# A change to a kernel

A Trainium2 kernel in raw Bass. Each change is traced through the code before it is run; then its result is given, and at the end why.

## The inputs

From the reference program:

~~~python
kernel_name = 'mk_metaformer_d1_conv_nchw256_r2_66d7ad'
_drawn_inputs = setup_inputs
def setup_inputs(seed: int=0):
    np.random.seed(seed)
    _w = jnp.asarray
    def _rec_inputs():
        import jax
        import jax.numpy as jnp
        _gk = jax.random.key(seed)
        x = -0.000125 + 0.9999 * jax.random.normal(jax.random.fold_in(_gk, 1), (32, 128, 32, 32), jnp.float32)
        return x
    x = _rec_inputs()
    def _L0_conv_setup():
        import jax, jax.numpy as jnp
        from jax import lax
        import numpy as np
        K = 3
        PAD = 1
        STRIDE = 1
        key = jax.random.key(seed)
        ks = jax.random.split(key, 6)
        b, c, h, w = (32, 128, 32, 32)
        dim = 128
        x = jax.random.normal(ks[0], (b, c, h, w), dtype=jnp.float32)
        w1 = jax.random.normal(ks[1], (dim * K * K, dim), dtype=jnp.float32) * 0.02
        b1 = jax.random.normal(ks[2], (dim * K * K,), dtype=jnp.float32) * 0.02
        w2 = jax.random.normal(ks[3], (dim * K * K, dim), dtype=jnp.float32) * 0.02
        b2 = jax.random.normal(ks[4], (dim * K * K,), dtype=jnp.float32) * 0.02
        bias = jnp.zeros((dim,), dtype=jnp.float32)
        return {'x': x, 'w1': w1, 'b1': b1, 'w2': w2, 'b2': b2, 'bias': bias}
    _L0_conv_all = _L0_conv_setup()
    _L0_conv_in = {k: v for k, v in _L0_conv_all.items() if k in ('w1', 'b1', 'w2', 'b2', 'bias')}
    del _L0_conv_all
    def _L0_ffn_setup():
        import jax, jax.numpy as jnp
        import numpy as np
        TOP_K = 2
        key = jax.random.key(seed)
        ks = jax.random.split(key, 4)
        B, L, D, H, E = (8, 2048, 128, 512, 8)
        s = 0.02
        return {'x': jax.random.normal(ks[0], (B, L, D), jnp.float32), 'Wg': jax.random.normal(ks[1], (D, E), jnp.float32) * s, 'bg': jnp.zeros((E,), jnp.float32), 'W1': jax.random.normal(ks[2], (E, D, H), jnp.float32) * s, 'b1': jnp.zeros((E, H), jnp.float32), 'W2': jax.random.normal(ks[3], (E, H, D), jnp.float32) * s, 'b2': jnp.zeros((E, D), jnp.float32)}
    _L0_ffn_all = _L0_ffn_setup()
    _L0_ffn_in = {k: v for k, v in _L0_ffn_all.items() if k in ('Wg', 'bg', 'W1', 'b1', 'W2', 'b2')}
    del _L0_ffn_all
    return {'x': x, 'L0_conv_w1': _L0_conv_in['w1'], 'L0_conv_b1': _L0_conv_in['b1'], 'L0_conv_w2': _L0_conv_in['w2'], 'L0_conv_b2': _L0_conv_in['b2'], 'L0_conv_bias': _L0_conv_in['bias'], 'L0_ffn_Wg': _L0_ffn_in['Wg'], 'L0_ffn_bg': _L0_ffn_in['bg'], 'L0_ffn_W1': _L0_ffn_in['W1'], 'L0_ffn_b1': _L0_ffn_in['b1'], 'L0_ffn_W2': _L0_ffn_in['W2'], 'L0_ffn_b2': _L0_ffn_in['b2']}
def setup_inputs(seed=0):
    import zlib
    import numpy as np
    out = dict(_drawn_inputs(seed))
    spreads = {'L0_conv_bias': (0.0, 0.33),
     'L0_ffn_bg': (0.0, 0.741),
     'L0_ffn_b1': (0.0, 0.8),
     'L0_ffn_b2': (0.0, 0.467)}
    factors = {'L0_ffn_Wg': 3.31, 'L0_ffn_W1': 6.1, 'L0_ffn_W2': 5.562}
    for name, (base, spread) in spreads.items():
        noise = np.random.default_rng([zlib.crc32(name.encode()), seed]).standard_normal(out[name].shape)
        drawn = base * np.exp(spread * noise) if base else spread * noise
        out[name] = jnp.asarray(drawn.astype(out[name].dtype))
    for name, factor in factors.items():
        out[name] = (out[name] * factor).astype(out[name].dtype)
    return out
~~~

## The kernel

This version passes the check below. Parts that the changes do not touch are left out, as marked.

~~~python
from contextlib import ExitStack
import concourse.bass as bass
from concourse import mybir
ALU = mybir.AluOpType
ACT = mybir.ActivationFunctionType
AX_X = mybir.AxisListType.X
F32 = mybir.dt.float32
F16 = mybir.dt.float16
BF16 = mybir.dt.bfloat16
I32 = mybir.dt.int32
U32 = mybir.dt.uint32
P = 128
# ... lines 13 to 18 left out
WSCALE = 64.0
class Chain:
    def __init__(self, eng, sem, per_round):
        self.eng, self.sem, self.per_round, self.base, self.n = eng, sem, per_round, 0, 0
# ... lines 23 to 26 left out
    def mark(self, ins):
        self.n += 1
        ins.then_inc(self.sem, 1)
    def wait(self):
        self.eng.wait_ge(self.sem, self.base + self.n)
# ... lines 32 to 36 left out
def conv_moe_block(nc, x, conv_w1, conv_b1, conv_w2, conv_b2, conv_bias, Wg, bg, W1, b1, W2, b2, out):
    NIMG, C, HH, WW = x.shape
    PIX = HH * WW
    NBLK = PIX // P
    NTOK = NIMG * PIX
    E, D, H = W1.shape
    HS = H // P
# ... lines 44 to 52 left out
    G = E + 1
# ... lines 54 to 56 left out
    NPAIR = E * (E - 1) // 2
    UP_A = 2
    NUP = UP_A * (2 * E - UP_A - 1) // 2
    NREG = max(NUP, NPAIR - NUP)
    T = 2 * P
    TB = T // P
    CAP = NTOK + 2 * T
# ... lines 64 to 74 left out
    O_1H, O_1L, O_2, O_B2 = 0, H, 2 * H, 4 * H
    EW = 4 * H + D
    RING = 12
# ... lines 78 to 86 left out
    with ExitStack() as ctx:
# ... lines 88 to 91 left out
        def sem(name):
            return ctx.enter_context(nc.semaphore(name))
        ones = sb("ones", [P, P])
        mean_w = sb("mean_w", [P, P])
        centre_w = sb("centre_w", [P, P])
        ident = sb("ident", [P, P])
# ... lines 98 to 107 left out
        stage = sb("stage", [P, E * H])
        wall = sb("wall", [P, E * EW], F16)
        wall_e = wall[:, :].rearrange("p (e w) -> p e w", w=EW)
        w2_e = wall_e[:, :, O_2:O_B2].rearrange("p e (s t d) -> p e s t d", s=HS, t=2)
        stage_1 = stage[:, :].rearrange("p (e h) -> p e h", e=E)
        stage_2 = stage[:, :].rearrange("p (e s d) -> p e s d", e=E, s=HS)
        b1r = sb("b1r", [E, H])
        b1n = sb("b1n", [E, H])
        b2st = sb("b2st", [P, E * D])
        b2_e = wall_e[:, :, O_B2:EW]
        b2low = sb("b2low", [P, E * D], F16)
# ... lines 119 to 127 left out
        psA = psum("psA", 1024)
        psV = psum("psV", 1024)
        psT = psum("psT", 1024)
        psG = psum("psG", 512)
        psR = psum("psR", 512)
        R_CNT, R_TAP = NB2 * NPAIR, (NB2 + 1) * NPAIR
        assert R_TAP + 4 * TAPS <= 512 and NB2 * G <= 512
        psVar, psConv = psV[:, 0:HALF], psV[:, HALF:2 * HALF]
        s_load = sem("weights_loaded")
        s_stage = sem("stage_loaded")
        s_const = sem("constants_made")
        s_ones, s_centre = sem("ones_made"), sem("centre_w_made")
# ... lines 140 to 146 stand in the diff
        s_setup_dve = sem("setup_dve")
        x_in = [sem(f"x_in{j}") for j in range(4)]
        xc_ready, sq_ready, var_ready, ln_ready, sd_ready = map(sem, ("xc_ready", "sq_ready", "var_ready", "ln_ready", "sd_ready"))
        l_ready, sum_ready = sem("l_ready"), sem("sum_ready")
        tap_ready, z_ready, ez_ready, taps_ready, diag_ready, conv_ready = map(
            sem, ("tap_ready", "z_ready", "ez_ready", "taps_ready", "diag_ready", "conv_ready"))
        cv_ready, x_used, x1_ready = map(sem, ("cv_ready", "x_used", "x1_ready"))
        tok_ready, stat_ready, ssq_ready, tln_ready, rstd_ready, kept = map(
            sem, ("tok_ready", "stat_ready", "ssq_ready", "tln_ready", "rstd_ready", "kept"))
        lg_ready, gap_ready, e2_ready, pairs_ready, rank_ready, idx_ready = map(
            sem, ("lg_ready", "gap_ready", "e2_ready", "pairs_ready", "rank_ready", "idx_ready"))
        rank_read, routed_ready = sem("rank_read"), sem("routed_ready")
        rows_out = [sem(f"rows_out{j}") for j in range(6)]
        ch_tap, ch_win, ch4, chb = map(sem, ("dve_tap_logits", "dve_window", "dve_s4", "dve_b"))
        tab_ready, tab_turned, tab_in, padded = map(sem, ("tab_ready", "tab_turned", "tab_in", "padded"))
        row_in = [sem(f"row_in{r}") for r in range(RING)]
        y_out = [sem(f"y_out{r}") for r in range(RING)]
        xn_done, row_seen = sem("xn_done"), sem("row_seen")
        xT_ready, xh_done, xl_done, h_ready, g_done, hi_dve, hi_act, lo_done, y_ready, ya_done, yt_done = map(
            sem, ("xT_ready", "xh_done", "xl_done", "h_ready", "g_done", "hi_dve", "hi_act", "lo_done", "y_ready",
                  "ya_done", "yt_done"))
        ye_in = [sem(f"ye_in{j}") for j in range(4)]
        yT_ready, o_ready = sem("yT_ready"), sem("o_ready")
        o_out = [sem(f"o_out{j}") for j in range(4)]
        yq_in = [sem(f"yq_in{c}") for c in range(4)]
        oq_out = [sem(f"oq_out{c}") for c in range(4)]
        oq_done = sem("oq_done")
# ... lines 174 to 211 left out
        xn = [sb(f"xn{q}", [P, TB, D]) for q in range(4)]
# ... lines 213 to 217 left out
        ya = [sb(f"ya{q}", [P, TB, 2 * D]) for q in range(4)]
        yt = [sb(f"yt{r}", [P, TB, D]) for r in range(RING)]
        yq = [sb(f"yq{c}", [P, 2, D]) for c in range(4)]
        oq = [sb(f"oq{c}", [P, QTR]) for c in range(4)]
        ye = [sb(f"ye{j}", [P, NBLK, D]) for j in range(4)]
# ... lines 223 to 226 left out
        spread = lambda t: t[:, :].unsqueeze(2).broadcast_to([P, NB2, E])
        per_blk = lambda t, n: t[:, :].unsqueeze(1).broadcast_to([P, NB2, n])
        FIRST, LAST = 6, NU - 2
        class Step:
# ... lines 231 to 236 stand in the diff
                return per * 2 * self.t + (per * (self.r - (stage - 1)) + more)
            def turns(self, stage):
                return self.t + (self.r - (stage - 1)) // 2
            def next(self):
# ... lines 241 to 243 left out
            def last(self, stage):
                return self.fixed and 2 * self.t + self.r - (stage - 1) == NU - 1
            def row_slot(self, stage):
                return 2 if self.last(stage) else self.slot(stage)
        def run_steps(eng, step):
            for s in range(FIRST):
                step(Step(s // 2, s % 2))
            with eng.Fori(FIRST // 2, LAST // 2, 1) as t:
                for r in range(2):
                    step(Step(t, r))
            for s in range(LAST, NU + 3):
# ... lines 255 to 261 stand in the diff
                first = eng.value_load(base_i[0:1, k:k + 1], min_val=k * CAP, max_val=k * CAP + NTOK)
            elif k < NPAIR:
                top = (k - NUP + 1) * CAP - 1
                first = eng.value_load(base_i[0:1, k:k + 1], min_val=top - NTOK, max_val=top) - (T - 1)
            else:
                first = NREG * CAP
            eng.dma_start(rows_dram[bass.ds(first, T), :].rearrange("(p b) f -> p b f", b=TB), pad_rows[:, :, :]).then_inc(padded, 16)
        block = ctx.enter_context(nc.Block())
        @block.sync
        def _(sp):
            for free in oq_out:
                sp.sem_inc(free, 16)
            sp.sem_inc(oq_done, 2)
            def load(n, q):
                sp.dma_start(xb[q][:, :], x_v[n] if isinstance(n, int) else x_v[bass.ds(n, 1)].rearrange("a c m -> (a c) m")).then_inc(x_in[q], 16)
            load(0, 0)
            for dst, src in (
# ... lines 279 to 283 left out
                (wg[:, :], Wg), (bgrow[:, :], row(bg, E)),
                (b1r[:, :], b1),
            ):
# ... lines 287 to 299 stand in the diff
                    load(4 * t + j + 4, j)
            sp.wait_ge(tab_ready, 1)
            for k in range(NPAIR // 2 + 1):
                pad(sp, k)
            sp.wait_ge(tab_in, 1)
            for j, turns in enumerate((NU // 2, NU // 2, NU // 2 - 1, NU // 2 - 1, 1, 1)):
                sp.wait_ge(rows_out[j], 16 * NBLK * turns)
            sp.wait_ge(padded, 16 * (NPAIR + 1))
            def load_rows(first, r):
                sp.dma_start(rt[r][:, :, :], rows_dram[bass.ds(first, T), :].rearrange("(p b) f -> p b f", b=TB)).then_inc(row_in[r], 16)
            def load_quarter(c, n):
                sp.dma_start(yq[c][:, :, :], y_img[bass.ds(n, 1), :, 2 * c:2 * c + 2, :].rearrange("a p b d -> (a p) b d")).then_inc(yq_in[c], 16)
            def store_quarter(c, n):
                sp.dma_start(out_v[bass.ds(n, 1), :, c * QTR:(c + 1) * QTR].rearrange("a c m -> (a c) m"), oq[c][:, :]).then_inc(oq_out[c], 16)
            def load_image(n):
                j = n % 4
                sp.dma_start(ye[j][:, :, :], y_img[n]).then_inc(ye_in[j], 16)
            def turnover(j, r, t):
                if not isinstance(j, int) or j < NT:
                    first = sp.value_load(tab[0:1, j:j + 1] if isinstance(j, int) else tab[0:1, bass.ds(j, 1)], min_val=0, max_val=NREG * CAP)
                sp.wait_ge(y_out[r], 16 * TB * t)
                if not isinstance(j, int) or j < NT:
                    load_rows(first, r)
                lag = Q_SP + 6
                c, n = (r - lag) % 4, 3 * t + (r - lag) // 4
                if not isinstance(j, int) or 0 <= j - lag < NQ:
                    sp.wait_ge(oq_done, j - lag + 3)
                    store_quarter(c, n)
                c, n = (r - Q_SP) % 4, 3 * t + (r - Q_SP) // 4
                if not isinstance(j, int) or 0 <= j - Q_SP < NQ:
                    if not isinstance(j, int) or j - Q_SP >= 4:
                        sp.wait_ge(xT_ready, j - Q_SP + Q_PE)
                    load_quarter(c, n)
            for r in range(RING):
                first = sp.value_load(tab[0:1, r:r + 1], min_val=0, max_val=NREG * CAP)
                load_rows(first, r)
            with sp.Fori(1, Q_SP // RING, 1) as t:
                for r in range(RING):
                    first = sp.value_load(tab[0:1, bass.ds(RING * t + r, 1)], min_val=0, max_val=NREG * CAP)
                    sp.wait_ge(y_out[r], 16 * TB * t)
# ... lines 340 to 352 left out
            for j in range(4):
                sp.wait_ge(o_out[j], 16)
                sp.wait_ge(oq_out[j], 16 + 16 * (NQ // 4))
        @block.gpsimd
        def _(pool):
# ... lines 358 to 402 left out
            def normalise(j, r, t):
# ... lines 404 to 408 left out
                for b in range(TB):
                    last = gp.tensor_scalar(xn[q][:, b, :], rt[r % RING][:, b, 0:D], rt[r % RING][:, b, RSTD:RSTD + 1],
                                            rt[r % RING][:, b, NMR:NMR + 1], ALU.mult, ALU.add)
                last.then_inc(xn_done, 1)
            def finish(j, r):
                pool.wait_ge(ya_done, 2 * j + 2)
                gp.tensor_tensor(yt[r][:, :, :], ya[r % 4][:, :, 0:D], ya[r % 4][:, :, D:2 * D], ALU.add).then_inc(yt_done, 1)
                pool.reg_alu(tiles, tiles, 1, ALU.add)
# ... lines 417 to 435 left out
        def _(act):
            sc_ = nc.scalar
            act.wait_ge(s_ones, 1)
            sc_.add_instruction(mybir.InstLoadActFuncSet(name=nc.get_next_instruction_name(), act_func_set_id=EXP_LN_TABLES, ins=[], outs=[]))
            def high_taps(n):
                act.wait_ge(s_setup_pe, n + 1)
                sc_.activation(cwT[:, n // 3, 3 * (n % 3):3 * (n % 3) + 3, 0, :], psT[:, (n % 2) * HALF:(n % 2) * HALF + 3 * P].rearrange("p (k c) -> p k c", c=P),
                               ACT.Copy, scale=(2 * (n // 3) - 1) * WSCALE).then_inc(s_setup_act, 1)
            def gate_bias():
                act.wait_ge(s_setup_pe, 7)
# ... lines 446 to 457 stand in the diff
                    act.wait_ge(sum_ready, st_.count(1, 2, k))
                sc_.activation(sq[:, :], psA[:, :], ACT.Square).then_inc(sq_ready, 1)
            def inv_std(st_, k, h):
# ... lines 461 to 463 left out
                sc_.activation(lnv[:, cols], psVar, ACT.Ln, bias=eps_c[:, :]).then_inc(ln_ready, 1)
                act.wait_ge(ln_ready, n)
                if not st_.fixed or st_.t + st_.r + k > 0:
                    act.wait_ge(l_ready, st_.count(1, 2, k))
                sc_.activation(sd[:, cols], lnv[:, cols], ACT.Exp, scale=-0.5).then_inc(sd_ready, 1)
            def sum_up(st_, k):
                act.wait_ge(l_ready, st_.count(1, 2, k + 1))
                sc_.activation(img(sq), inner(2 * st_.slot(1) + k), ACT.Copy, scale=1.0 / PIX, accum_out=pooled[st_.slot(1)][:, 0, k:k + 1]).then_inc(sum_ready, 1)
            def diagonals(st_, k):
                act.wait_ge(taps_ready, st_.count(2, 1, 1))
                if not st_.fixed or 2 * st_.t + st_.r > 1:
                    act.wait_ge(conv_ready, st_.count(2, 4, 2 * k - 2))
                for m, tap in enumerate(taps_pe[k]):
                    last = sc_.activation(diag[k][:, m, :], ident[:, :], ACT.Copy, scale=taps[st_.slot(2)][:, tap, k:k + 1])
                last.then_inc(diag_ready, 1)
            def take(st_, k, h):
                act.wait_ge(conv_ready, st_.count(2, 4, 2 * k + h + 1))
                if not st_.fixed or 2 * st_.t + st_.r > 1:
                    act.wait_ge(x_used, st_.count(2, 2, k - 1))
                sc_.activation(cv[k][:, h * HALF:(h + 1) * HALF], psConv, ACT.Identity, bias=conv_b[:, :], scale=1.0).then_inc(cv_ready, 1)
            def token_std(st_, k):
                n = st_.count(3, 2, k + 1)
                act.wait_ge(tok_ready, n)
                if not st_.fixed or st_.count(3, 1, 0) > 0:
                    act.wait_ge(lg_ready, st_.count(3, 1, 0))
                sc_.activation(negm[st_.slot(3)][:, k * NBLK:(k + 1) * NBLK], psG[:, 0:NB2 * G].rearrange("p (b g) -> p b g", g=G)[:, k * NBLK:(k + 1) * NBLK, E],
                               ACT.Copy, scale=-1.0).then_inc(stat_ready, 1)
                act.wait_ge(stat_ready, n)
                for b in range(NBLK):
                    last = sc_.activation(spent[:, b * P:(b + 1) * P], psT[:, b * P:(b + 1) * P], ACT.Square, bias=negm[st_.slot(3)][:, k * NBLK + b:k * NBLK + b + 1],
# ... lines 494 to 496 left out
                sc_.activation(tln[:, :], ssq[:, :], ACT.Ln, bias=eps_t[:, :], scale=1.0 / D).then_inc(tln_ready, 1)
                act.wait_ge(tln_ready, n)
                sc_.activation(rstd[st_.slot(3)][:, k * NBLK:(k + 1) * NBLK], tln[:, :], ACT.Exp, scale=-0.5).then_inc(rstd_ready, 1)
            def keep(st_, k):
                p = st_.row_slot(3)
                if not st_.fixed or (st_.turns(3) > 0 and not st_.last(3)):
                    act.wait_ge(rows_out[2 * p + k], 16 * NBLK * st_.turns(3))
                blks = slice(k * NBLK, (k + 1) * NBLK)
                sc_.activation(rows[p][:, blks, 0:D], psT[:, :].rearrange("p (b d) -> p b d", d=D), ACT.Copy, scale=0.5)
                act.wait_ge(rstd_ready, st_.count(3, 2, k + 1))
                sc_.activation(rows[p][:, blks, RSTD], rstd[st_.slot(3)][:, blks], ACT.Copy, scale=2.0).then_inc(kept, 1)
            def step(st_):
                if st_.first:
# ... lines 510 to 515 stand in the diff
                    if k == 1 and st_.on(4):
                        act.wait_ge(gap_ready, st_.count(4, 1, 1))
                        sc_.activation(e2[:, :, :], gaps[:, :, :], ACT.Exp).then_inc(e2_ready, 1)
                    if st_.on(1):
                        inv_std(st_, k, 0)
                    if st_.first and k == 0:
                        for n in range(2, 4):
# ... lines 523 to 538 stand in the diff
                        sum_up(st_, k)
                    if st_.on(3):
                        token_std(st_, k)
# ... lines 542 to 556 stand in the diff
            run_steps(act, step)
# ... lines 558 to 566 stand in the diff
                    act.wait_ge(h_ready, 4 * j - 12)
                sc_.activation(xh[r % 4][:, :], psA[:, 512 * (r % 2):512 * (r % 2) + T], ACT.Copy).then_inc(xh_done, 1)
            def out_quarter(j, r):
                c, m = r % 4, j - Q_PE
                act.wait_ge(xT_ready, j + 4)
                act.wait_ge(oq_out[c], 4 * j - 4 * c - 4 * Q_PE + 16)
                sc_.activation(oq[c][:, :], psA[:, 512 * ((r + 3) % 2) + T:512 * ((r + 3) % 2) + T + QTR], ACT.Copy).then_inc(oq_done, 1)
            def gelu(j, side, r):
                q = r % 2
                for n in range(2):
# ... lines 577 to 580 left out
                    sc_.activation(g[side][:, cols], hbank[side][:, cols], ACT.Gelu, scale=1.0 / WSCALE).then_inc(g_done, 1)
                for n in range(1 - side, 2):
# ... lines 583 to 586 left out
                    sc_.activation(gh[side][q][:, cols], g[side][:, cols], ACT.Copy).then_inc(hi_act, 1)
# ... lines 588 to 617 left out
        def _(pe):
            te = nc.tensor
            def turn_weights(n):
# ... lines 621 to 624 left out
                for m in range(3):
                    a, tap = divmod(3 * n + m, TAPS)
                    last = te.transpose(psT[:, (n % 2) * HALF + m * P:(n % 2) * HALF + (m + 1) * P], cw[:, a, tap * P:(tap + 1) * P], ident[:, :])
                last.then_inc(s_setup_pe, 1)
            def gate_products():
                te.matmul(psG[:, 64:64 + E], ones[0:1, :], bgrow[:, :], start=True, stop=True)
                te.matmul(psG[:, 128:128 + E], mean_w[:, :], wg[:, :], start=True, stop=True).then_inc(s_setup_pe, 1)
            pe.wait_ge(s_centre, 1)
            def centre(st_, k, h):
                j = 2 * st_.slot(1) + k
                if h == 0:
                    pe.wait_ge(x_in[j], 16 * (st_.turns(1) + 1))
                    if not st_.fixed or st_.t + st_.r + k > 0:
                        pe.wait_ge(l_ready, st_.count(1, 2, k))
                ins = te.matmul(psA[:, h * HALF:(h + 1) * HALF], centre_w[:, :], xb[j][:, h * HALF:(h + 1) * HALF], start=True, stop=True)
                if h == 1:
                    ins.then_inc(xc_ready, 1)
            def variance(st_, k, h):
                if h == 0:
                    pe.wait_ge(sq_ready, st_.count(1, 2, k + 1))
                if not st_.fixed or st_.t + st_.r + k + h > 0:
                    pe.wait_ge(ln_ready, st_.count(1, 4, 2 * k + h))
                te.matmul(psVar, mean_w[:, :], sq[:, h * HALF:(h + 1) * HALF], start=True, stop=True).then_inc(var_ready, 1)
            def setup_done():
                pe.wait_ge(s_const, 3)
# ... lines 650 to 655 stand in the diff
                    if st_.on(4):
                        pe.wait_ge(rank_read, st_.count(4, 1, 1))
                for tap in range(TAPS * quarter // 4, TAPS * (quarter + 1) // 4):
                    at = R_TAP + 4 * tap
                    for a in range(2):
                        both = pool16[st_.slot(1)][:, a, :, :].rearrange("p n k -> p (n k)")
                        te.matmul(psR[:, at:at + 4], cwT[:, a, tap, 0, :], both, start=(a == 0), stop=False, skip_group_check=True)
                        last = te.matmul(psR[:, at:at + 2], cwT[:, a, tap, 1, :], both[:, 0:2], start=False, stop=(a == 1), skip_group_check=True)
                if quarter == 3:
                    last.then_inc(tap_ready, 1)
# ... lines 666 to 671 stand in the diff
                    pe.wait_ge(kept, st_.count(3, 2, k))
                for b in range(NBLK):
                    te.transpose(psT[:, b * P:(b + 1) * P], x1[j][:, b * P:(b + 1) * P], ident[:, :])
                    at = (k * NBLK + b) * G
                    last = te.matmul(psG[:, at:at + G], x1[j][:, b * P:(b + 1) * P], wgc[:, :], start=True, stop=True)
                last.then_inc(tok_ready, 1)
            def conv(st_, k, h, m):
                j = 2 * st_.slot(2) + k
                if m == 0:
                    if h == 0:
                        pe.wait_ge(diag_ready, st_.count(2, 2, k + 1))
                    if not st_.fixed or st_.count(2, 4, 2 * k + h) > 0:
# ... lines 684 to 686 left out
                ins = te.matmul(psConv.rearrange("p (h w) -> p h w", w=WW), diag[k][:, m, :], lp[j][:, y:y + HH // 2, dx:dx + WW],
# ... lines 688 to 690 left out
            def ranks(st_):
# ... lines 692 to 697 left out
                te.matmul(psR[:, 0:R_CNT], tri_b[:, :], pairs[:, :, :].rearrange("p b k -> p (b k)"), start=True, stop=False, skip_group_check=True)
                for n, src in ((1, pairs), (2, by2), (4, by4), (8, by8)):
                    pair_of = psR[:, 0:R_CNT].rearrange("p (c t u k) -> p t c u k", t=2, u=n, k=NPAIR)
                    firsts = src[:, :, :].rearrange("p (c t) k -> p t c k", t=2)[:, 0]
                    te.matmul(pair_of[:, 1], ones_b[:, :], firsts.unsqueeze(2).broadcast_to([P, NB2 // (2 * n), n, NPAIR]),
                              start=False, stop=False, skip_group_check=True)
                last = te.matmul(psR[:, R_CNT:R_CNT + NPAIR], ones_b[:, :], by16[:, 0, :], start=False, stop=True, skip_group_check=True)
                last.then_inc(rank_ready, 1)
            def step(st_):
                if st_.first:
# ... lines 708 to 711 left out
                for k in range(2):
# ... lines 713 to 718 left out
                    if st_.first and k == 0:
# ... lines 720 to 726 left out
                    if st_.first and k == 0:
# ... lines 728 to 734 left out
                        ranks(st_)
                    if st_.on(2):
                        for m in range(len(taps_pe[0]) if k == 0 else N_PE - 2):
                            conv(st_, k, 1, m)
# ... lines 739 to 744 stand in the diff
                    if quarter < 2:
                        if st_.on(2):
                            conv(st_, 1, 1, N_PE - 2 + quarter)
                    elif st_.next().on(1):
# ... lines 749 to 773 stand in the diff
                pe.load(off[r % 4] + off[r % 4 + 1], tab_off[0:1, at:at + 4] if isinstance(j, int) else tab_off[0:1, bass.ds(at, 4)])
            def weights(r, side):
                return pe.snap(off[r % 4][side], min_val=0, max_val=(E - 1) * EW)
            def turn_rows(j, r):
# ... lines 778 to 781 left out
                for b in range(TB):
                    last = te.transpose(psA[:, 512 * (r % 2) + b * P:512 * (r % 2) + (b + 1) * P], xn[r % 4][:, b, :], ident[:, :])
                return last
            def turn_quarter(j, r):
                c, at = r % 4, 512 * ((r + 3) % 2) + T
# ... lines 787 to 790 left out
                for b in range(2):
                    last = te.transpose(psA[:, at + b * P:at + (b + 1) * P], yq[c][:, b, :], ident[:, :])
                return last
            def up(j, side, r):
# ... lines 795 to 797 left out
                for s in range(HS):
# ... lines 799 to 801 left out
                    high = wall[:, bass.ds(w + (O_1H + s * P), P)]
                    te.matmul(out_, high, xh[r % 4][:, :], start=True, stop=False)
                    te.matmul(out_, high, xl[r % 4][:, :], start=False, stop=False)
                    last = te.matmul(out_, wall[:, bass.ds(w + (O_1L + s * P), P)], xh[r % 4][:, :], start=False, stop=True)
                    if s % 2 == 1:
                        last.then_inc(h_ready, 1)
            def down(j, side, r):
                w, q = weights(r, side), r % 2
                bank = ybank[side]
# ... lines 811 to 863 left out
            for j in range(4):
# ... lines 865 to 867 left out
                for b in range(NBLK):
                    last = te.transpose(hbank[j % 2][:, b * P:(b + 1) * P], ye[j][:, b, :], ident[:, :])
                last.then_inc(yT_ready, 1)
        @block.vector
        def _(dve):
            v = nc.vector
            dve.wait_ge(s_ones, 2)
            v.tensor_tensor(centre_w[:, :], ident[:, :], mean_w[:, :], ALU.subtract).then_inc(s_centre, 1)
            def low_taps(n):
                dve.wait_ge(s_setup_act, n + 1)
                dve.wait_ge(s_setup_pe, n + 1)
                part = cwT[:, n // 3, 3 * (n % 3):3 * (n % 3) + 3, :, :]
                v.scalar_tensor_tensor(out=part[:, :, 1, :], in0=psT[:, (n % 2) * HALF:(n % 2) * HALF + 3 * P].rearrange("p (k c) -> p k c", c=P),
                                       scalar=(2 * (n // 3) - 1) * WSCALE, in1=part[:, :, 0, :], op0=ALU.mult, op1=ALU.subtract).then_inc(s_setup_low, 1)
            def setup():
# ... lines 883 to 886 left out
                v.tensor_scalar(pair_base[:, 0:NUP], pair_base[:, 0:NUP], float(CAP), None, ALU.mult)
                v.tensor_scalar(pair_base[:, NUP:NPAIR], pair_base[:, NUP:NPAIR], float(CAP), float(CAP * (1 - NUP) - 1), ALU.mult, ALU.add).then_inc(s_setup_dve, 1)
                dve.wait_ge(s_setup_dve, 1)
                v.tensor_copy(hist[:, 0:NPAIR], pair_base[:, :])
# ... lines 891 to 897 stand in the diff
                for e in range(first, end):
                    dve.wait_ge(s_high2, e + 1)
# ... lines 900 to 905 stand in the diff
                dve.wait_ge(s_setup_dve, 3)
                v.tensor_copy(b2_e[32:33], b2low[32:33, :].rearrange("p (e d) -> p e d", e=E)).then_inc(s_low, 1)
            sd_count = dve.alloc_register("sd_count")
# ... lines 909 to 911 left out
            def norm(st_, k):
# ... lines 913 to 916 left out
                v.tensor_tensor_reduce(inner(j), img(psA), img(sd), 1.0, LEAST, ALU.mult, ALU.max, pooled[st_.slot(1)][:, 1, k:k + 1]).then_inc(l_ready, 1)
            def split_pooled(st_):
# ... lines 919 to 923 left out
                v.tensor_tensor(parts[:, :, 1, :], src[:, :, :], parts[:, :, 0, :], ALU.subtract).then_inc(pool16_ready, 1)
            def tap_softmax(st_):
                link = c_tap.link
                prod = lambda n: psR[:, R_TAP:R_TAP + 4 * TAPS].rearrange("p (t n k) -> p n t k", n=2, k=2)[:, n]
                both = lambda t: t.unsqueeze(2).broadcast_to([P, TAPS, 2])
                w = taps[st_.slot(1)]
                dve.wait_ge(tap_ready, st_.count(1, 1, 1))
                link(v.scalar_tensor_tensor(out=zt[:, :, :], in0=prod(0), scalar=1.0 / WSCALE, in1=both(cbd[:, :]), op0=ALU.mult, op1=ALU.add))
                link(v.scalar_tensor_tensor(out=z[:, :, :], in0=prod(1), scalar=1.0 / WSCALE, in1=zt[:, :, :], op0=ALU.mult, op1=ALU.add))
                link(v.tensor_reduce(zt[:, :, :], z[:, :, :].unsqueeze(3), AX_X, ALU.max))
                v.tensor_tensor(zd[:, :, :], z[:, :, :], zt[:, :, :], ALU.subtract).then_inc(z_ready, 1)
                dve.wait_ge(ez_ready, st_.count(1, 1, 1))
                link(v.tensor_reduce(zm[:, :, :], ez[:, :, :].unsqueeze(3), AX_X, ALU.add))
                link(v.reciprocal(zt[:, :, :], zm[:, :, :]))
                link(v.tensor_tensor(w[:, :, :], ez[:, :, :], zt[:, :, :], ALU.mult))
                v.tensor_scalar(w[:, CENTER, :], w[:, CENTER, :], 1.0, None, ALU.add).then_inc(taps_ready, 1)
                c_tap.end()
            def add_image(st_, k):
                j = 2 * st_.slot(2) + k
                dve.wait_ge(cv_ready, st_.count(2, 4, 2 * k + 2))
                v.tensor_tensor(x1[j][:, :], cv[k][:, :], xb[j][:, :], ALU.add).then_inc(x_used, 1)
# ... lines 945 to 959 left out
            def shifts(st_):
# ... lines 961 to 963 left out
                v.tensor_tensor(lg[:, :, :], gates[:, :, 0:E], spread(rstd[p]), ALU.mult).then_inc(lg_ready, 1)
# ... lines 965 to 978 left out
            def second_choice(st_):
# ... lines 980 to 996 left out
                v.tensor_tensor(gaps[:, :, 0], gap[:, :], gaps[:, :, 1], ALU.subtract).then_inc(gap_ready, 1)
            def place(st_):
# ... lines 999 to 1001 left out
                at = st_.count(4, NPAIR, 0)
                now, after = ((hist[:, a:a + NPAIR] if st_.fixed else hist[:, bass.ds(a, NPAIR)]) for a in (at, at + NPAIR))
                link(v.tensor_tensor(pos[:, :, :], psR[:, 0:R_CNT].rearrange("p (b k) -> p b k", k=NPAIR), now.unsqueeze(1).broadcast_to([P, NB2, NPAIR]), ALU.add))
                v.tensor_tensor(after, now, psR[:, R_CNT:R_CNT + NPAIR], ALU.add).then_inc(rank_read, 1)
            def number(st_):
                link = c4.link
                link(v.tensor_tensor(pos[:, :, :], pos[:, :, :], pairs[:, :, :], ALU.mult))
                link(v.tensor_reduce(idf[:, :], pos[:, :, :], AX_X, ALU.add))
                if not st_.fixed or (st_.turns(4) > 0 and not st_.last(4)):
                    for k in range(2):
                        dve.wait_ge(rows_out[2 * st_.slot(4) + k], 16 * NBLK * st_.turns(4))
                v.scalar_tensor_tensor(out=idx[st_.row_slot(4)][:, :], in0=idf[:, :], scalar=-1.0, in1=idf[:, :], op0=ALU.mult, op1=ALU.max).then_inc(idx_ready, 1)
            def weigh(st_):
# ... lines 1015 to 1017 left out
                link(v.tensor_tensor(den[:, :], e2[:, :, 0], e2[:, :, 1], ALU.add))
                link(v.reciprocal(wa[:, :], den[:, :]))
                dve.wait_ge(kept, st_.count(4, 2, 2))
                v.scalar_tensor_tensor(out=r_[:, :, W_LO:W_HI + 1], in0=wa[:, :].unsqueeze(2).broadcast_to([P, NB2, 2]), scalar=1.0 / WSCALE, in1=e2[:, :, :],
                                       op0=ALU.mult, op1=ALU.mult)
                v.tensor_scalar(r_[:, :, NMR], nmr[st_.slot(4)][:, :], 1.0, None, ALU.add)
                dve.wait_ge(idx_ready, st_.count(4, 1, 1))
                v.tensor_scalar(r_[:, :, ID].bitcast(I32), r_[:, :, ID].bitcast(I32), 4 * PIX, None, ALU.add).then_inc(routed_ready, 1)
                c4.end()
            N_DVE = len(DVE_TAPS)
            def step(st_):
                if st_.on(3):
                    window(st_, 3, 1, 0, 4)
                if st_.first:
# ... lines 1032 to 1044 stand in the diff
                    first_choice(st_)
                    second_choice(st_)
# ... lines 1047 to 1052 stand in the diff
                    place(st_)
                if st_.on(1):
                    split_pooled(st_)
                if st_.on(4):
# ... lines 1057 to 1060 left out
                    shifts(st_)
                if st_.on(2):
                    window(st_, 2, 0, 3, N_DVE - 1)
                if st_.on(1):
# ... lines 1065 to 1073 stand in the diff
            dve.wait_ge(idx_ready, NU)
            v.tensor_copy(base_i[:, :], hist[:, NU * NPAIR:(NU + 1) * NPAIR]).then_inc(tab_ready, 1)
            link(v.memset(up_to, 0.0))
            link(v.tensor_tensor(seen.rearrange("p (s k) -> p s k", k=NPAIR), hist[:, NPAIR:(NU + 1) * NPAIR].rearrange("p (s k) -> p s k", k=NPAIR),
                                 pair_base[:, :].unsqueeze(1).broadcast_to([P, NU, NPAIR]), ALU.subtract))
            link(v.scalar_tensor_tensor(out=seen, in0=seen, scalar=-1.0, in1=seen, op0=ALU.mult, op1=ALU.max))
            link(v.tensor_scalar(seen, seen, float(T - 1), None, ALU.add))
# ... lines 1081 to 1083 left out
            link(v.tensor_tensor(new, up_to[:, KS:KS + QF], up_to[:, 0:QF], ALU.subtract))
            link(v.tensor_tensor(jump, up_to[:, 1:1 + QF], up_to[:, KS:KS + QF], ALU.subtract))
            link(v.tensor_tensor_scan(tend, new, zero28[:, 0:1].broadcast_to([P, QF]), 0.0, ALU.add, ALU.add))
            for c in range(NT_COLS):
                link(v.tensor_scalar(ge, tend, tile_no[:, c:c + 1], None, ALU.is_le))
                link(v.tensor_reduce(tq[:, c:c + 1], ge, AX_X, ALU.add))
                link(v.tensor_tensor(sel, ge, jump, ALU.mult))
                link(v.tensor_reduce(tst[:, c:c + 1], sel, AX_X, ALU.add))
# ... lines 1092 to 1094 left out
            link(v.tensor_scalar(over[:, :], tq[:, :], float(QF), float(NREG * CAP // T), ALU.is_ge, ALU.mult))
            link(v.tensor_scalar(trow[:, :], tp[:, :], float(CAP // T), None, ALU.mult))
            link(v.tensor_tensor(tt1[:, :], tile_no[:, :], tst[:, :], ALU.add))
            link(v.tensor_tensor(trow[:, :], trow[:, :], tt1[:, :], ALU.add))
            link(v.tensor_scalar(down_[:, :], tp[:, :], float(NUP), None, ALU.is_ge))
            link(v.tensor_tensor(tt1[:, :], tt1[:, :], down_[:, :], ALU.mult))
            link(v.scalar_tensor_tensor(out=trow[:, :], in0=tt1[:, :], scalar=-2.0, in1=trow[:, :], op0=ALU.mult, op1=ALU.add))
            link(v.scalar_tensor_tensor(out=trow[:, :], in0=down_[:, :], scalar=float((CAP - T - NUP * CAP) // T), in1=trow[:, :], op0=ALU.mult, op1=ALU.add))
# ... lines 1103 to 1105 left out
            link(v.tensor_scalar(tb_[:, :], tp[:, :], 1.0, None, ALU.add))
            for s in range(1, E - 1):
                link(v.tensor_scalar(tt1[:, :], tp[:, :], float(OFF[s]), None, ALU.is_ge))
                link(v.tensor_tensor(ta[:, :], ta[:, :], tt1[:, :], ALU.add))
# ... lines 1110 to 1127 stand in the diff
            def split(j, side, r):
                q = r % 2
                if not isinstance(j, int) or j >= 2:
                    dve.wait_ge(y_ready, 2 * j + side - 3)
                for n in range(2):
# ... lines 1133 to 1139 left out
                    v.tensor_tensor(gl[side][q][:, cols], g[side][:, cols], gh[side][q][:, cols], ALU.subtract).then_inc(lo_done, 1)
            def combine(j, side, r):
# ... lines 1142 to 1147 left out
                for b in range(TB):
                    bank = ybank[side][:, 2 * b * D:2 * (b + 1) * D]
                    if side == 0:
                        last = v.scalar_tensor_tensor(out=ya[q][:, b, :].rearrange("p (n d) -> p n d", n=2), in0=bank.rearrange("p (n d) -> p n d", n=2),
                                                      scalar=rt[slot][:, b, W_LO:W_LO + 1],
                                                      in1=rt[slot][:, b:b + 1, 0:D].broadcast_to([P, 2, D]), op0=ALU.mult, op1=ALU.add)
                    else:
                        last = v.scalar_tensor_tensor(out=ya[q][:, b, :], in0=bank, scalar=rt[slot][:, b, W_HI:W_HI + 1], in1=ya[q][:, b, :],
                                                      op0=ALU.mult, op1=ALU.add)
# ... lines 1157 to 1202 left out
~~~

## The check

Each version is built for the chip and then run in the instruction-level simulator with its race detector on. The run must end, and the outputs must be finite and agree with the reference within bounds. A version can fail by a data race, a semaphore race, a deadlock, NaN or inf, wrong values, a read of memory that it has not written, or a refusal by the build. The simulator fills memory that was never written with NaN and refuses most reads of bytes that still belong to an earlier tile.

## Change 1, to the kernel above

~~~diff
--- before.py
+++ after.py
@@ -140,7 +140,7 @@
         s_high2 = sem("w2_high")
         s_b2, s_b1 = sem("b2_loaded"), sem("b1_negated")
         s_high, s_low = sem("weights_high"), sem("weights_low")
-        s_shift, s_shifted = sem("shift_products"), sem("weights_shifted")
+        s_w1_centred, s_w1_high, s_w1_low = sem("w1_centred"), sem("w1_high"), sem("w1_low")
         s_setup_pe = sem("setup_products")
         s_setup_act, s_setup_low = sem("setup_act"), sem("setup_low")
         pool16_ready = sem("pool16_ready")
@@ -231,6 +231,8 @@
             def __init__(self, t, r):
                 self.t, self.r, self.fixed = t, r, isinstance(t, int)
                 self.first = self.fixed and t + r == 0
+            def is_step(self, n):
+                return self.fixed and 2 * self.t + self.r == n
             def on(self, stage):
                 return not self.fixed or 0 <= 2 * self.t + self.r - (stage - 1) < NU
             def count(self, stage, per, more):
@@ -255,7 +257,8 @@
                 step(Step(s // 2, s % 2))
         hbank = (psV, psT)
         ybank = (psG, psR)
-        shift_bank = [bank[:, half:half + H] for bank in (psA, psV, psT) for half in (0, 512)] + [psG[:, :], psR[:, :]]
+        w1_bank = [psT[:, 0:H], psT[:, 512:512 + H], psG[:, 0:H]]
+        W1_PARTS = ((0, 3), (3, 6), (6, E))
         HT = HS * T // 2
         def pad(eng, k):
             if k < NUP:
@@ -287,13 +290,11 @@
                 sp.dma_start(dst, src).then_inc(s_load, 16)
             for j in range(1, 4):
                 load(j, j)
-            sp.dma_start(stage_2, W2.rearrange("e (s p) d -> p e s d", p=P)).then_inc(s_stage, 16)
+            sp.dma_start(stage_1, W1.rearrange("e d h -> d e h")).then_inc(s_stage, 16)
             sp.wait_ge(s_const, 1)
             b2_flat = b2.rearrange("(a e) d -> a (e d)", a=1)
             sp.dma_start(b2st[0:1, :], b2_flat).then_inc(s_b2, 16)
             sp.dma_start(b2st[32:33, :], b2_flat).then_inc(s_b2, 16)
-            sp.wait_ge(s_low, 1)
-            sp.dma_start(stage_1, W1.rearrange("e d h -> d e h")).then_inc(s_stage, 16)
             with sp.Fori(0, NIMG // 4 - 1, 1) as t:
                 for j in range(4):
                     sp.wait_ge(x_used, 4 * t + j + 1)
@@ -446,12 +447,16 @@
                 sc_.activation(bgb[:, :], psG[:, 64:64 + E], ACT.Copy).then_inc(s_setup_act, 1)
             def high_w2(first, end):
                 if first == 0:
-                    act.wait_ge(s_stage, 16)
+                    act.wait_ge(s_stage, 32)
                 for e in range(first, end):
                     sc_.activation(w2_e[:, e, :, 0, :], stage_2[:, e, :, :], ACT.Copy, scale=WSCALE).then_inc(s_high2, 1)
             def high_b2():
                 act.wait_ge(s_b2, 32)
                 sc_.activation(b2_e, b2st[:, :].rearrange("p (e d) -> p e d", e=E), ACT.Copy, scale=WSCALE).then_inc(s_high, 2)
+            def high_w1(part):
+                for e in range(*W1_PARTS[part]):
+                    act.wait_ge(s_w1_centred, e + 1)
+                    sc_.activation(wall_e[:, e, O_1H:O_1L], w1_bank[e % 3], ACT.Copy, scale=WSCALE).then_inc(s_w1_high, 1)
             def square(st_, k):
                 act.wait_ge(xc_ready, st_.count(1, 2, k + 1))
                 if not st_.fixed or st_.t + st_.r + k > 0:
@@ -510,6 +515,9 @@
                     square(st_, 0)
                     for n in range(2):
                         high_taps(n)
+                if st_.is_step(2):
+                    high_w1(2)
+                    act.dma_start(stage_2, W2.rearrange("e (s p) d -> p e s d", p=P)).then_inc(s_stage, 16)
                 if st_.on(2):
                     diagonals(st_, 0)
                 for k in range(2):
@@ -523,16 +531,15 @@
                             high_taps(n)
                     if k == 0 and st_.on(2):
                         diagonals(st_, 1)
-                    if st_.first and k == 1:
-                        high_w2(E - 2, E)
+                    if k == 0 and st_.is_step(1):
+                        high_b2()
+                        high_w1(0)
                     if st_.on(1):
                         inv_std(st_, k, 1)
                     if st_.first and k == 0:
                         for n in range(4, 6):
                             high_taps(n)
                         gate_bias()
-                    if st_.first and k == 1:
-                        high_b2()
                     if st_.on(2):
                         take(st_, k, 0)
                     if st_.on(1):
@@ -542,15 +549,17 @@
                         keep(st_, k)
                     if st_.on(2):
                         take(st_, k, 1)
-                    if st_.first and k == 0:
-                        high_w2(0, E // 2)
                     if st_.on(1):
                         if k == 0:
                             square(st_, 1)
-                    if st_.first and k == 0:
-                        high_w2(E // 2, E - 2)
+                    if k == 0 and st_.is_step(1):
+                        high_w1(1)
+                    if k == 0 and st_.is_step(3):
+                        high_w2(0, E // 2)
                 if st_.next().on(1):
                     square(st_.next(), 0)
+                if st_.is_step(3):
+                    high_w2(E // 2, E)
                 if st_.on(1):
                     act.wait_ge(z_ready, st_.count(1, 1, 1))
                     sc_.activation(ez[:, :, :], zd[:, :, :], ACT.Exp).then_inc(ez_ready, 1)
@@ -558,9 +567,6 @@
             act.wait_ge(tab_ready, 1)
             for k in range(NPAIR // 2 + 1, NPAIR + 1):
                 pad(act, k)
-            for e in range(E):
-                act.wait_ge(s_shifted, e + 1)
-                sc_.activation(wall_e[:, e, O_1H:O_1L], stage_1[:, e, :], ACT.Copy, scale=WSCALE).then_inc(s_high, 1)
             def high(j, r):
                 act.wait_ge(xT_ready, j + 1)
                 if not isinstance(j, int) or j >= 4:
@@ -650,6 +656,15 @@
                 pe.wait_ge(s_setup_act, 7)
                 pe.wait_ge(s_setup_low, 6)
                 pe.wait_ge(s_setup_dve, 2)
+            def centre_w1(part):
+                if part == 0:
+                    pe.wait_ge(s_stage, 16)
+                    pe.wait_ge(s_b1, 1)
+                for e in range(*W1_PARTS[part]):
+                    if e >= 3:
+                        pe.wait_ge(s_w1_low, e - 2)
+                    te.matmul(w1_bank[e % 3], centre_w[:, :], stage_1[:, e, :], start=True, stop=False)
+                    te.matmul(w1_bank[e % 3], ident[0:E, e:e + 1].broadcast_to([E, P]), b1n[:, :], start=False, stop=True).then_inc(s_w1_centred, 1)
             def tap_logits(st_, quarter):
                 if quarter == 0:
                     pe.wait_ge(pool16_ready, st_.count(1, 1, 1))
@@ -666,6 +681,8 @@
             def turn(st_, k):
                 j = 2 * st_.slot(3) + k
                 pe.wait_ge(x1_ready, st_.count(3, 2, k + 1))
+                if k == 0 and st_.is_step(2):
+                    pe.wait_ge(s_w1_low, E)
                 if k == 0 and (not st_.fixed or st_.count(3, 1, 0) > 0):
                     pe.wait_ge(lg_ready, st_.count(3, 1, 0))
                 if not st_.fixed or st_.count(3, 2, k) > 0:
@@ -739,6 +756,8 @@
                     if k == 0 and st_.on(1):
                         for h in range(2):
                             centre(st_, 1, h)
+                    if k == 0 and st_.is_step(1):
+                        centre_w1(1)
                 if st_.first:
                     setup_done()
                 for quarter in range(4):
@@ -749,25 +768,22 @@
                         centre(st_.next(), 0, quarter - 2)
                     if st_.on(1):
                         tap_logits(st_, quarter)
+                for part, at in ((0, 0), (2, 1)):
+                    if st_.is_step(at):
+                        centre_w1(part)
             run_steps(pe, step)
-            pe.wait_ge(s_stage, 32)
-            pe.wait_ge(s_b1, 1)
             pe.wait_ge(cv_ready, 2 * NIMG)
             pe.wait_ge(l_ready, NIMG)
             pe.wait_ge(kept, NIMG)
             pe.wait_ge(lg_ready, NU)
             pe.wait_ge(idx_ready, NU)
-            for e in range(E):
-                te.matmul(shift_bank[e], ones[:, :], stage_1[:, e, :], start=True, stop=False)
-                te.matmul(shift_bank[e], ident[0:E, e:e + 1].broadcast_to([E, P]), b1n[:, :], start=False, stop=True).then_inc(s_shift, 1)
             pe.wait_ge(tab_ready, 2)
-            pe.wait_ge(s_shifted, 2)
             for n, col in enumerate((trow, ta, tb_)):
                 for c in range(NT_COLS):
                     last = te.matmul(psA[0:1, (n * NT_COLS + c) * P:(n * NT_COLS + c + 1) * P], col[:, c:c + 1], ident[:, :], start=True, stop=True)
             last.then_inc(tab_turned, 1)
             pe.wait_ge(tab_in, 1)
-            pe.wait_ge(s_low, 2 + E)
+            pe.wait_ge(s_low, 2)
             off = [[pe.alloc_register(f"off{q}{side}") for side in range(2)] for q in range(4)]
             def experts(j, r):
                 at = 2 * j
@@ -891,7 +907,7 @@
             def gate_weights():
                 dve.wait_ge(s_setup_act, 7)
                 v.tensor_tensor(cbd[:, :], cb[:, 1, :], cb[:, 0, :], ALU.subtract)
-                v.tensor_scalar(b1n[:, :], b1r[:, :], -1.0, None, ALU.mult).then_inc(s_b1, 1)
+                v.tensor_scalar(b1n[:, :], b1r[:, :], 1.0 / D, None, ALU.mult).then_inc(s_b1, 1)
                 v.memset(wgc[:, E:G], 1.0 / D)
                 v.tensor_tensor(wgc[:, 0:E], wg[:, :], psG[:, 128:128 + E], ALU.subtract).then_inc(s_setup_dve, 1)
             def low_w2(first, end):
@@ -900,6 +916,10 @@
                     last = v.scalar_tensor_tensor(out=w2_e[:, e, :, 1, :], in0=stage_2[:, e, :, :], scalar=WSCALE, in1=w2_e[:, e, :, 0, :], op0=ALU.mult, op1=ALU.subtract)
                 if end == E:
                     last.then_inc(s_low, 1)
+            def low_w1(part):
+                for e in range(*W1_PARTS[part]):
+                    dve.wait_ge(s_w1_high, e + 1)
+                    v.scalar_tensor_tensor(out=wall_e[:, e, O_1L:O_2], in0=w1_bank[e % 3], scalar=WSCALE, in1=wall_e[:, e, O_1H:O_1L], op0=ALU.mult, op1=ALU.subtract).then_inc(s_w1_low, 1)
             def low_b2():
                 dve.wait_ge(s_high, 2)
                 v.scalar_tensor_tensor(out=b2low[:, :].rearrange("p (e d) -> p e d", e=E), in0=b2st[:, :].rearrange("p (e d) -> p e d", e=E), scalar=WSCALE, in1=b2_e, op0=ALU.mult, op1=ALU.subtract).then_inc(s_setup_dve, 1)
@@ -1032,13 +1052,16 @@
                     for n in range(4):
                         low_taps(n)
                     setup()
+                if st_.is_step(2):
+                    low_w1(2)
                 if st_.on(1):
                     norm(st_, 0)
                 if st_.first:
                     for n in range(4, 6):
                         low_taps(n)
                     gate_weights()
-                    low_w2(0, E // 2)
+                if st_.is_step(1):
+                    low_w1(0)
                 if st_.on(3):
                     window(st_, 3, 1, 4, N_DVE)
                 if st_.on(4):
@@ -1047,6 +1070,8 @@
                 if st_.on(2):
                     add_image(st_, 0)
                     window(st_, 2, 0, 0, 3)
+                if st_.is_step(1):
+                    low_w1(1)
                 if st_.on(1):
                     norm(st_, 1)
                 if st_.on(4):
@@ -1065,9 +1090,12 @@
                     tap_softmax(st_)
                 if st_.on(2):
                     add_image(st_, 1)
-                if st_.first:
+                if st_.is_step(1):
+                    low_b2()
+                if st_.is_step(3):
+                    low_w2(0, E // 2)
+                if st_.is_step(4):
                     low_w2(E // 2, E)
-                    low_b2()
             run_steps(dve, step)
             cb_ = Chain(dve, chb, 0)
             link = cb_.link
@@ -1110,18 +1138,12 @@
                 link(v.scalar_tensor_tensor(out=tb_[:, :], in0=tt1[:, :], scalar=float(1 - OFF[s] + OFF[s - 1]), in1=tb_[:, :],
                                             op0=ALU.mult, op1=ALU.add))
             v.tensor_scalar(tb_[:, :], tb_[:, :], float(E - 1), None, ALU.min).then_inc(tab_ready, 1)
-            for e in range(E):
-                dve.wait_ge(s_shift, e + 1)
-                v.scalar_tensor_tensor(out=stage_1[:, e, :], in0=shift_bank[e], scalar=-1.0 / D, in1=stage_1[:, e, :], op0=ALU.mult, op1=ALU.add).then_inc(s_shifted, 1)
             dve.wait_ge(tab_turned, 1)
             n = NT_COLS * P
             v.tensor_scalar(tab[:, :], psA[0:1, 0:n], float(T), None, ALU.mult)
             for side in range(2):
                 last = v.tensor_scalar(tab_off[:, :].rearrange("a (n s) -> a n s", s=2)[:, :, side], psA[0:1, (side + 1) * n:(side + 2) * n], float(EW), None, ALU.mult)
             last.then_inc(tab_in, 1)
-            for e in range(E):
-                dve.wait_ge(s_high, 2 + e + 1)
-                v.scalar_tensor_tensor(out=wall_e[:, e, O_1L:O_2], in0=stage_1[:, e, :], scalar=WSCALE, in1=wall_e[:, e, O_1H:O_1L], op0=ALU.mult, op1=ALU.subtract).then_inc(s_low, 1)
             def low(j, r):
                 dve.wait_ge(xh_done, j + 1)
                 v.tensor_tensor(xl[r % 4][:, :], psA[:, 512 * (r % 2):512 * (r % 2) + T], xh[r % 4][:, :], ALU.subtract).then_inc(xl_done, 1)
~~~

### Trace

1. Diff by hunk.
   - Semaphores: `s_shift`, `s_shifted` go; `s_w1_centred`, `s_w1_high`, `s_w1_low` come.
   - `Step.is_step(n)`: true for one fixed step.
   - `w1_bank`: psT 0:512, psT 512:1024, psG 0:512; `W1_PARTS` is (0,3), (3,6), (6,8).
   - Sync: W1 is loaded into `stage_1` first; the `s_low` wait and the second stage load go.
   - Activation: `high_w1`; W2 load issued in step 2; `high_b2` to step 1; `high_w2` to step 3, waiting for 32.
   - Tensor: `centre_w1` in steps 0 and 1; `turn` waits on `s_w1_low`; tail shift products go; final `s_low` wait becomes 2.
   - Vector: `b1n` scaled by 1/D; `low_w1` in steps 1 and 2; `low_b2` in step 1; `low_w2` in steps 3 and 4; tail shift and low loops go.

2. Do the guards fire once each? `run_steps` runs steps 0 to 5 with integer t and r, then the loop with a register t, then fixed steps from `LAST`. `is_step` demands `self.fixed`, so 0 to 4 each match once in the first six and never in the loop.

3. Is the arithmetic the same? Before: `b1n = -b1`, bank = sum(W1) - b1, then `-1.0 / D * bank + W1` = W1 - mean + b1/D. After: `centre_w` is `ident - mean_w`, symmetric, so the first matmul gives W1 - mean; the second adds `b1n` = b1/D to every row through the one-hot column. The two agree. High half is 64·W in fp16, low is 64·W minus high, as before. Each product is 512 fp32 columns, one bank, and the group opens and closes with nothing else in the bank. The vector instruction has one PSUM input and one SBUF input, which the Trainium skill's PSUM page permits.

4. First trip, tensor queue, end of step 0. `centre_w1(0)` overwrites psT and psG. Could `high_taps`, `low_taps`, `gate_bias` or `gate_weights` still be reading them? `setup_done` stands before the quarter loop and waits `s_setup_act` 7 (six taps plus the gate bias), `s_setup_low` 6 and `s_setup_dve` 2 (the instruction that reads psG 128 onward). Those cover every reader. `stage_1` is covered by `s_stage` 16, `b1n` by `s_b1` 1 and `centre_w` by the initial `s_centre` wait. Counts 1, 2, 3 go to `s_w1_centred`.

5. Step 1, bank reuse. `centre_w1(1)` runs e = 3, 4, 5 and waits `s_w1_low` 1, 2, 3; e = 3 lands on the bank of e = 0. `low_w1` for e = 0 waits `s_w1_high` 1, so the activation read is over too. `centre_w1(2)` runs e = 6, 7 with waits 4 and 5, banks 0 and 1, last used by e = 3, 4. Matches `e - 2`. No two engines meet in a bank.

6. Is there a cycle in step 1? Activation: `high_w1(0)` needs only counts from the end of tensor step 0; then `inv_std(k=0, h=1)` lets the vector `norm(0)` finish, after which `low_w1(0)` runs. Tensor reaches `centre_w1(1)` behind `centre(st_, 1, h)`, which already waits for that norm; `low_w1(0)` is next on the vector queue, needing `s_w1_high` 3, already given. Activation then takes both convolution halves, squares, and reaches `high_w1(1)`, which needs the tensor products just issued. Vector `low_w1(1)` stands after `add_image(st_, 0)`, needing `cv_ready` from takes before `high_w1(1)`. The printed order puts conv of half 1 before `centre(1)`, so no engine waits on something behind its own wait.

7. End of step 1 and step 2. `centre_w1(2)` needs `s_w1_low` 5, from `low_w1(1)`, before `norm(1)`, whose result `tap_logits` needed anyway. Activation opens step 2 with `high_w1(2)`, waiting 7 and 8. Vector `low_w1(2)` follows only the first window of step 2, whose body is left out but which works on the image taken in step 1. Then `turn` with k = 0 waits `s_w1_low` 8 before writing psT and psG; k = 1 follows on the same queue. Stage 3 starts exactly at step 2, so no earlier token transpose touches those banks. Closed.

8. Does the W2 load overwrite live W1? Both `stage_1` and `stage_2` view `stage`. Only the tensor products read `stage_1` now. `act.dma_start(stage_2, ...)` is issued after the activation queue waited `s_w1_centred` 8, the last of those products. The skill's DMA page notes that the wait sits on the issuing sequencer before dispatch, so the write cannot start earlier.

9. Can the two loads confuse `s_stage`? The skill's DMA page warns that two transfers in flight on one semaphore can fill each other's count. Here the second is issued only after tensor passed `s_stage` 16, hence after the first landed. `high_w2` waits for 32, the full total. Not ambiguous.

10. W2 and b2. `high_w2(0, 4)` and `(4, 8)` run in activation step 3; vector `low_w2(0, 4)` waits `s_high2` 1 to 4 at the end of step 3, the rest in step 4, and the last gives `s_low` 1. `high_b2` waits `s_b2` 32 in step 1, raises `s_high` to 2, and `low_b2` follows at the end of vector step 1, with `s_setup_dve` 3 and its own `s_low` increment. Total 2, equal to the final wait. `sp` no longer needs `s_low`.

11. Tail. Is anything uncovered by the removed loops? W1 halves: tensor itself waited `s_w1_low` 8, which follows all `s_w1_high`. The row products write psA without `s_shifted` 2, but `l_ready` NIMG and `tab_ready` 2 come first, after all norms. psV is closed by `cv_ready` and `l_ready`, psT by `kept`, psG by `lg_ready`, psR by `idx_ready`. Table scratch such as `seen` and `up_to` is defined in left-out lines; whether it shares bytes with the W1 half of `wall`, now written early, cannot be read here.

12. Weighing. No printed line leaves a race, a cycle or a wrong count. The riskiest new access is the W2 load over `stage_1`, closed by `act.wait_ge(s_w1_centred, e + 1)` at e = 7; next is `turn` over the borrowed banks, closed by `pe.wait_ge(s_w1_low, E)`. What remains is the unseen scratch placement. The forecast is a pass.

Verdict before the run: it passes the check (chance of passing: 86 in 100).

### Result

The version passed the check. It also gave the right result on a Trainium2 chip.

## Why change 1 passed

A near version deadlocked:

~~~text
DeadlockException: Deadlock detected!
simulate(): machine quiescent with 17 timeline(s) still parked — deadlock:
  core 0 I-11289: parked on SemWait { wait: SyncWait { sync_type: semaphore, id: 129, ant_name: Some("tap_ready"), wait_mode: sem_ge_imm, wait_value: Some(2), wait_reg: None }, receive_overhead_ns: 7 }
  core 0 I-1716: parked on SemWait { wait: SyncWait { sync_type: semaphore, id: 151, ant_name: Some("routed_ready"), wait_mode: sem_ge_reg, wait_value: None, wait_reg: Some("Pool_routed") }, receive_overhead_ns: 8 }
[cut]
~~~

From that version to this one:

~~~diff
--- before.py
+++ after.py
@@ -296,6 +296,4 @@
             sp.dma_start(b2st[0:1, :], b2_flat).then_inc(s_b2, 16)
             sp.dma_start(b2st[32:33, :], b2_flat).then_inc(s_b2, 16)
-            sp.wait_ge(s_w1_centred, E)
-            sp.dma_start(stage_2, W2.rearrange("e (s p) d -> p e s d", p=P)).then_inc(s_stage, 16)
             with sp.Fori(0, NIMG // 4 - 1, 1) as t:
                 for j in range(4):
@@ -518,4 +516,7 @@
                     for n in range(2):
                         high_taps(n)
+                if st_.is_step(2):
+                    high_w1(2)
+                    act.dma_start(stage_2, W2.rearrange("e (s p) d -> p e s d", p=P)).then_inc(s_stage, 16)
                 if st_.on(2):
                     diagonals(st_, 0)
@@ -534,6 +535,4 @@
                         high_b2()
                         high_w1(0)
-                    if k == 0 and st_.is_step(2):
-                        high_w1(2)
                     if st_.on(1):
                         inv_std(st_, k, 1)
@@ -556,9 +555,9 @@
                     if k == 0 and st_.is_step(1):
                         high_w1(1)
-                    if k == 0 and st_.is_step(2):
+                    if k == 0 and st_.is_step(3):
                         high_w2(0, E // 2)
                 if st_.next().on(1):
                     square(st_.next(), 0)
-                if st_.is_step(2):
+                if st_.is_step(3):
                     high_w2(E // 2, E)
                 if st_.on(1):
@@ -1054,4 +1053,6 @@
                         low_taps(n)
                     setup()
+                if st_.is_step(2):
+                    low_w1(2)
                 if st_.on(1):
                     norm(st_, 0)
@@ -1062,6 +1063,4 @@
                 if st_.is_step(1):
                     low_w1(0)
-                if st_.is_step(2):
-                    low_w1(2)
                 if st_.on(3):
                     window(st_, 3, 1, 4, N_DVE)
@@ -1094,6 +1093,8 @@
                 if st_.is_step(1):
                     low_b2()
-                if st_.is_step(2):
-                    low_w2(0, E)
+                if st_.is_step(3):
+                    low_w2(0, E // 2)
+                if st_.is_step(4):
+                    low_w2(E // 2, E)
             run_steps(dve, step)
             cb_ = Chain(dve, chb, 0)
~~~

The easiest place to break is the sync queue's order between the W2 load and the image loads.

In the near version sync ran `sp.wait_ge(s_w1_centred, E)`, with E = 8, ahead of the `Fori` that loads image 4 onward. Counts 7 and 8 come from `centre_w1(2)`, which tensor issues after the quarter loop of step 1. Inside that loop, quarter 2 runs `centre(st_.next(), 0, quarter - 2)`. For step 2 `turns(1)` is 1, so it waits for 32 on an `x_in` semaphore. The opening loads give each only 16, and the second load is in the `Fori`, behind the sync wait. Tensor and sync wait on each other.

The message fits. `tap_ready` 2 is `tap_softmax` of step 1, and tensor raises it only in quarter 3, after the blocked `centre`. The Pool wait on `routed_ready` is likely downstream. The tensor and sync entries are not among the printed lines.

This version deletes the sync wait and issues `act.dma_start(stage_2, ...)` after `high_w1(2)`. Its `act.wait_ge(s_w1_centred, e + 1)` reaches 8 at e = 7, so all reads of `stage_1` are over, while sync goes on to image 4 after `x_used` 1. The deciding rule is from the code: a wait blocks everything behind it on its queue.

The trace in hindsight. The forecast was right. Step 8 decided the data side: the load over `stage_1` follows `s_w1_centred` 8 on the activation queue. The liveness side was left thin. Step 6 looked for a cycle in step 1 but never followed `centre(st_.next(), 0, quarter - 2)` to `x_in` 32 and the sync `Fori`, and step 10 says of sync only that it "no longer needs `s_low`". That is the place where the near version stopped. Step 7 leaned on the left-out window body and step 11 on unseen scratch placement; the pass settles both for the simulator, and the chip run gave the right result.

To carry over. When a load that reuses a staging buffer is moved, check which queue holds its wait, and whether later loads on that queue feed the very instructions that must run before the awaited increment.
